# A change to a kernel

A Trainium2 kernel in raw Bass. Each change is traced through the code before it is run; then its result is given, and at the end why.

## The inputs

From the reference program:

~~~python
kernel_name = 'mk_prb_d2_jaxref_r8_25bf72'
~~~

The reference program's inputs, by name, type and shape:

~~~text
L0_attn_x: float32 [4, 256, 512]
L0_attn_Win: float32 [64, 512]
L0_attn_bin: float32 [64]
L0_attn_ln1_w: float32 [4, 64]
L0_attn_ln1_b: float32 [4, 64]
L0_attn_phz_re: float32 [4, 64]
L0_attn_phz_im: float32 [4, 64]
L0_attn_lc_re: float32 [4, 64]
L0_attn_lc_im: float32 [4, 64]
L0_attn_sc_lin: float32 [4, 64]
L0_attn_ln2_w: float32 [4, 64]
L0_attn_ln2_b: float32 [4, 64]
L0_attn_W1: float32 [4, 256, 64]
L0_attn_b1: float32 [4, 256]
L0_attn_W2: float32 [4, 64, 256]
L0_attn_b2: float32 [4, 64]
L0_attn_lnl_w: float32 [64]
L0_attn_lnl_b: float32 [64]
L0_attn_Wout: float32 [512, 64]
L0_attn_bout: float32 [512]
L0_ffn_gate_t: int32 [1792, 512]
L0_ffn_up_t: int32 [1792, 512]
L0_ffn_down_t: int32 [512, 1792]
L0_ffn_gate_s: float32 [1792]
L0_ffn_up_s: float32 [1792]
L0_ffn_down_s: float32 [512]
L1_attn_mask: int32 [512, 512]
L1_attn_weight: float32 [512, 512]
L1_attn_bias: float32 [512]
L1_ffn_U1: float32 [512, 128]
L1_ffn_V1: float32 [128, 2752]
L1_ffn_U2: float32 [1376, 128]
L1_ffn_V2: float32 [128, 512]
L1_ffn_b1: float32 [2752]
L1_ffn_b2: float32 [512]
~~~

## The kernel

This version passes the check below. Parts that the changes do not touch are left out, as marked.

~~~python
from contextlib import ExitStack
import concourse.bass as bass
from concourse import mybir
F32 = mybir.dt.float32
F32R = mybir.dt.float32r
F16 = mybir.dt.float16
I32 = mybir.dt.int32
ALU = mybir.AluOpType
ACT = mybir.ActivationFunctionType
AX = mybir.AxisListType
P = 128
NTOK, D = 1024, 512
NBLK = 2
BT = NTOK // NBLK
TPB = BT // P
KT = D // P
SEQ = 256
SPB = BT // SEQ
DEPTH, DIM, DFF = 4, 64, 256
FH = DFF // P
FF = 1792
FT = FF // P
INTER, RANK = 1376, 128
IT = -(-INTER // P)
MB = 32
EPS = 1e-5
SEED = 1597463007.0
# ... lines 28 to 58 stand in the diff
        for f in range(FT):
            slots += [[("gate", b, f)], [("up", b, f)]]
        for t in range(TPB):
# ... lines 62 to 135 stand in the diff
    def take(key, bank=None):
        nonlocal n
        if bank is None:
            n += n % RING == open_bank
            bank = n % RING
# ... lines 141 to 143 left out
    for step in order:
        kind = step[0]
        if kind in ("xt", "yt", "t1", "t3", "tf", "wo", "maskones", "gate", "up", "u1"):
# ... lines 147 to 152 left out
        elif kind == "w1":
            for half in range(FH):
                take((*step, half))
        elif kind == "hidden":
            take(("hgate", *step[1:]))
            take(("hup", *step[1:]))
        elif kind == "attn":
            take(step, RING + 1 if step[2] == 0 else None)
# ... lines 161 to 167 stand in the diff
    casts = [s[1:] for s in order if s[0] == "cast"]
    ternary = [c for c in casts if c[0] in ("gate", "up", "down")]
    general = [c for c in casts if c[0] in ("U1", "V1", "U2", "w", "V2")]
    source = {"gate": gate, "up": up, "down": down, "mask": mask, "w": weight}
    with ExitStack() as ctx:
        def sb(name, shape, dt=F32, at=ctx):
            return at.enter_context(nc.sbuf_tensor(name, shape, dt))
        def sem(name):
            return ctx.enter_context(nc.semaphore(name))
        def overlay(first, second):
            size = lambda group: sum(w * (2 if dt == F16 else 4) for _, w, dt in group)
            small, large = sorted((first, second), key=size)
            with ExitStack() as s:
                tiles = {n: s.enter_context(nc.sbuf_tensor(n, [P, w], dt)) for n, w, dt in small}
            tiles |= {n: ctx.enter_context(nc.sbuf_tensor(n, [P, w], dt)) for n, w, dt in large}
            return tiles
# ... lines 184 to 190 stand in the diff
        bc = sb("bc", [P, 4, D])
        row64 = sb("row64", [1, DEPTH + 1, DIM])
        r0 = overlay([("XT", KT * BT, F32), ("xh0", KT * BT, F16), ("xl0", KT * BT, F16)],
# ... lines 194 to 212 stand in the diff
        tmp = sb("tmp", [P, D])
# ... lines 214 to 221 stand in the diff
        msum = sb("msum", [P, KT * D // MB])
        m01 = sb("m01", [P, KT * D // MB])
        tile = lambda group, name, a: group[name][:].rearrange("p (a n) -> p a n", a=a)
        XT = tile(r0, "XT", KT)
        xh = [tile(r0, "xh0", KT), xb1[0][:]]
        xl = [tile(r0, "xl0", KT), xb1[1][:]]
        yh = [tile(r0, "yh0", KT), tile(r2, "yh1", KT)]
        yl = [tile(r0, "yl0", KT), tile(r2, "yl1", KT)]
        codes = {"gate": tile(r1, "gatew", FT), "up": tile(r1, "upw", FT), "down": tile(r3, "downw", FT)}
        hidh, hidl = tile(r2, "hidh", FT), tile(r2, "hidl", FT)
        acth, actl = tile(r2, "acth", 2), tile(r2, "actl", 2)
        lno = [tile(r4, f"lno{b}", TPB) for b in range(NBLK)]
# ... lines 234 to 247 stand in the diff
        DOWN_S, BOUT, BIAS1, BIAS2 = range(4)
# ... lines 249 to 255 stand in the diff
        xn_ready = sem("xn_ready")
        xt_hi, xt_lo = sem("xt_hi"), sem("xt_lo")
        yt_hi, yt_lo = sem("yt_hi"), sem("yt_lo")
        x_biased, y_biased = sem("x_biased"), sem("y_biased")
        codes_ready = sem("codes_ready")
        part_hi, part_lo = sem("part_hi"), sem("part_lo")
        masked = sem("masked")
        mask_on = sem("mask_on")
        silu_ready = sem("silu_ready")
        hid_ready = sem("hid_ready")
        hid_hi, hid_lo = sem("hid_hi"), sem("hid_lo")
        h_full = [sem(f"h_full{b}") for b in range(NBLK)]
        ln_ready = [sem(f"ln_ready{b}") for b in range(NBLK)]
        y_ready = [sem(f"y_ready{b}") for b in range(NBLK)]
        z_ready = [sem(f"z_ready{b}") for b in range(NBLK)]
        ff_ready = [sem(f"ff_ready{b}") for b in range(NBLK)]
        size_ready, rad_ready = sem("size_ready"), sem("rad_ready")
        tables_ready = sem("tables_ready")
        p_hi, p_lo, z_hi, z_lo = sem("p_hi"), sem("p_lo"), sem("z_hi"), sem("z_lo")
        out_ready, out_done = sem("out_ready"), sem("out_done")
# ... lines 276 to 282 stand in the diff
        def released(key):
            kind, b, *rest = key if len(key) > 1 else (*key, 0)
            at = b * TPB + (rest[0] if rest else 0) + 1
            return {
                "xt": lambda: (xt_hi, at),
                "yt": lambda: (yt_lo, at),
                "t1": lambda: (y_ready[b], 2 * rest[0] + 1),
                "t3": lambda: (y_ready[b], 2 * rest[0] + 2),
                "tf": lambda: (y_ready[b], 2 * DEPTH + 1),
# ... lines 292 to 317 left out
        def chunk_range(kind, i):
            c0, c1 = {"V1": V1_CHUNKS, "U2": U2_CHUNKS}[kind][i] if kind in ("V1", "U2") else \
                (i * D, (i + 1) * D)
            return c0, c1
        def unit(b, f):
            return b * FT + f
        def unit1(b, i):
            return NBLK * FT + b * IT + i
        rows_of = lambda i: min(P, INTER - i * P)
        ln_count = 2 * DEPTH + 1
# ... lines 328 to 337 stand in the diff
                    before = casts[n - NSTAGE]
                    if before in ternary:
                        sp.wait_ge(codes_ready, ternary.index(before) + 1)
                    elif before in general:
                        sp.wait_ge(part_lo, general.index(before) + 1)
                    else:
                        sp.wait_ge(masked, before[1] + 1)
                if kind in ("V1", "U2"):
                    c0, c1 = chunk_range(kind, i)
                    src = (v1 if kind == "V1" else u2)[:, c0:c1]
                elif kind in ("U1", "V2"):
                    src, c0, c1 = (u1 if kind == "U1" else v2), 0, D
                else:
                    src, c0, c1 = source[kind][i], 0, D
                dst = stage[:, n % NSTAGE, 0:c1 - c0]
                if kind not in ("gate", "up", "down", "mask"):
                    dst = dst.bitcast(F32)
# ... lines 355 to 360 stand in the diff
            for t in range(TPB, 2 * TPB):
                sp.dma_start(X[:, t, :], x[t]).then_inc(x_in[t], 16)
            for n in range(4, len(casts)):
                load(n)
            for t in range(NTOK // P):
                sp.wait_ge(out_ready, t + 1)
                sp.dma_start(out[t], X[:, t, :]).then_inc(out_done, 16)
            sp.wait_ge(out_done, 16 * (NTOK // P))
        @block.tensor
        def _(pe):
# ... lines 371 to 381 left out
            def low_rank_down(b, i):
                n = unit1(b, i)
                pe.wait_ge(hid_lo, n + 1)
                if i == 0:
                    if b == 0:
                        pe.wait_ge(part_lo, general.index(("U2", 0)) + 1)
                        pe.wait_ge(ln_ready[0], ln_count)
                    else:
                        pe.wait_ge(z_lo, 1)
                if b == 0 and i * RANK // D > 0:
                    pe.wait_ge(part_lo, general.index(("U2", i * RANK // D)) + 1)
                K, c = rows_of(i), slice(i * RANK, (i + 1) * RANK)
                mm = three_passes(banks[RING][:], [w[0:K, c] for w in split["U2"]],
                                  [a[0:K, n % 2, :] for a in (acth, actl)], i == 0, i == IT - 1)
                return mm.then_inc(full[RING] if i == IT - 1 else act_used, 1)
            pe.wait_ge(prm_in, 16)
            for step in order:
                kind = step[0]
                if kind in ("xt", "yt"):
                    layer = 0 if kind == "xt" else 1
                    transpose_tile(step, xn_ready, (layer * NBLK + step[1]) * TPB + step[2] + 1)
                elif kind == "win":
# ... lines 404 to 409 stand in the diff
                                      start=(t == 0 and k == 0), stop=False, skip_group_check=True)
                        mm = pe.matmul(h[b][:, t, :], col("ones", 0, P)[0:1, :], row64[0:1, DEPTH, :],
                                       start=False, stop=False, skip_group_check=True)
                    mm.then_inc(h_full[b], 1)
                elif kind in ("t1", "t3", "tf"):
                    b = step[1]
                    count = DEPTH * 2 + 1 if kind == "tf" else 2 * step[2] + (1 if kind == "t1" else 2)
                    wait_bank(pe, step)
                    pe.wait_ge(ln_ready[b], count)
# ... lines 419 to 422 left out
                elif kind == "z":
                    _, b, l = step
# ... lines 425 to 429 left out
                elif kind == "w1":
                    _, b, l = step
                    pe.wait_ge(y_ready[b], 2 * l + 2)
                    pe.wait_ge(w64_in, 16)
# ... lines 434 to 438 left out
                elif kind == "w2":
                    _, b, l = step
                    pe.wait_ge(ff_ready[b], FH * (l + 1))
# ... lines 442 to 449 left out
                elif kind == "wo":
                    _, b, t = step
                    wait_bank(pe, step)
                    pe.wait_ge(y_ready[b], 2 * DEPTH + 1)
                    pe.matmul(bank_of(step)[:], ymini[b][0:DIM, t * P:(t + 1) * P], woutt,
                              start=True, stop=True).then_inc(full_of(step), 1)
                elif kind in ("gate", "up"):
                    _, b, f = step
# ... lines 458 to 465 left out
                elif kind == "down":
                    _, b, t, q = step
# ... lines 468 to 482 left out
                elif kind == "maskones":
                    wait_bank(pe, step)
                    pe.wait_ge(masked, KT)
                    pe.matmul(bank_of(step)[:, 0:KT * D // MB], col("blockones", 0, P), msum[:],
                              start=True, stop=True).then_inc(full_of(step), 1)
                elif kind == "u1":
# ... lines 489 to 491 left out
                    pe.wait_ge(part_lo, general.index(("U1", 0)) + 1)
# ... lines 493 to 497 left out
                elif kind == "hidden":
                    _, b, i = step
                    if i == 0:
                        pe.wait_ge(p_lo, b + 1)
                    if b == 0:
                        pe.wait_ge(part_lo, general.index(("V1", (INTER + i * P + rows_of(i) - 1) // D)) + 1)
                    for key, off in ((("hgate", b, i), 0), (("hup", b, i), INTER)):
                        wait_bank(pe, key)
                        c = slice(off + i * P, off + i * P + rows_of(i))
                        three_passes(bank_of(key)[0:rows_of(i), :], [w[:, c] for w in split["V1"]],
                                     [ph, pl], True, True).then_inc(full_of(key), 1)
# ... lines 509 to 514 left out
                elif kind == "attn":
                    _, b, t = step
# ... lines 517 to 519 left out
                    if (b, t) == (0, 0):
                        pe.wait_ge(ln_ready[1], ln_count)
# ... lines 522 to 525 left out
                elif kind == "out":
                    _, b, t = step
# ... lines 528 to 533 left out
        def _(act):
            def hidden_hi(n):
                act.wait_ge(hid_ready, n + 1)
                if n < NBLK * FT:
                    if n == FT:
                        wait_full(act, ("down", 0, TPB - 1))
                    act.activation(hidh[:, n % FT, :], hid[:, n % 2, :], ACT.Copy).then_inc(hid_hi, 1)
                else:
                    b, i = divmod(n - NBLK * FT, IT)
                    K = rows_of(i)
                    if i >= 2:
                        act.wait_ge(act_used, b * (IT - 1) + i - 1)
                    act.activation(acth[0:K, n % 2, :], hid[0:K, n % 2, :], ACT.Copy).then_inc(hid_hi, 1)
            act.wait_ge(prm_in, 16)
            for step in order:
                kind = step[0]
                if kind == "xt":
                    _, b, t = step
                    if b == 1 and t == 0:
                        act.wait_ge(h_full[0], 1)
                        act.wait_ge(xt_lo, TPB)
                    wait_full(act, step)
                    src = bank_of(step)[:].rearrange("p (k n) -> p k n", k=KT)
# ... lines 557 to 563 stand in the diff
                    _, b, t = step
                    wait_full(act, step)
                    src = bank_of(step)[:].rearrange("p (k n) -> p k n", k=KT)
                    act.activation(yh[b][:, :, t * P:(t + 1) * P], src, ACT.Copy).then_inc(yt_hi, 1)
                elif kind == "t1":
                    _, b, l = step
                    wait_full(act, step)
                    act.activation(ymini[b], bank_of(step)[:], ACT.Silu, bias=col("ln1_b", l),
                                   scale=col("ln1_w", l)).then_inc(y_ready[b], 1)
                elif kind in ("t3", "tf"):
# ... lines 574 to 577 left out
                    act.activation(ymini[b][0:DIM, :], bank_of(step)[0:DIM, :], ACT.Identity,
                                   bias=c[0:DIM, :], scale=w[0:DIM, :]).then_inc(y_ready[b], 1)
                elif kind == "w1":
                    _, b, l = step
                    for half in range(FH):
                        key = (*step, half)
                        wait_full(act, key)
                        act.activation(yff[b][:, half, :], bank_of(key)[:], ACT.Silu,
                                       bias=col("b1", l * FH + half)).then_inc(ff_ready[b], 1)
                elif kind == "gate":
                    _, b, f = step
# ... lines 589 to 592 left out
                    act.activation(silu[:, n % 2, :], bank_of(step)[:], ACT.Silu,
                                   scale=col("gate_s", f)).then_inc(silu_ready, 1)
# ... lines 595 to 598 left out
                elif kind == "u1":
                    wait_full(act, step)
                    act.activation(ph, bank_of(step)[:], ACT.Copy).then_inc(p_hi, 1)
                elif kind == "hidden":
                    _, b, i = step
# ... lines 604 to 607 left out
                    act.activation(silu[0:K, n % 2, :], bank_of(("hgate", b, i))[0:K, :], ACT.Silu,
                                   bias=col("fb_gate", i)[0:K, :]).then_inc(silu_ready, 1)
                    if i >= 1:
                        hidden_hi(n - 1)
                elif kind == "hidden_end":
                    hidden_hi(unit1(step[1], IT - 1))
                elif kind == "zcopy":
                    wait_full(act, ("zsum", step[1]))
                    act.activation(zh, banks[RING][:], ACT.Copy).then_inc(z_hi, 1)
# ... lines 617 to 637 stand in the diff
                if kind == "stats":
                    _, layer, b, t = step
                    n = b * TPB + t
                    if layer == 0:
# ... lines 642 to 656 stand in the diff
                    dve.wait_ge(xt_hi, b * TPB + t + 1)
                    c = slice(t * P, (t + 1) * P)
                    emit(dve.tensor_tensor(xl[b][:, :, c], XT[:, :, c], xh[b][:, :, c], ALU.subtract), xt_lo)
                elif kind == "yt":
                    _, b, t = step
                    dve.wait_ge(yt_hi, b * TPB + t + 1)
                    c = slice(t * P, (t + 1) * P)
# ... lines 664 to 722 stand in the diff
                    _, what, i = step
                    landed(dve, step[1:])
                    c0, c1 = chunk_range(what, i)
                    src = stage[:, slot(step[1:]), 0:c1 - c0]
                    if what in codes:
                        emit(dve.tensor_copy(codes[what][:, i, :], src), codes_ready)
                    elif what == "mask":
                        nb = D // MB
                        emit(dve.tensor_reduce(msum[:, i * nb:(i + 1) * nb],
                                               src.rearrange("p (a n) -> p a n", n=MB), AX.X, ALU.add),
# ... lines 733 to 741 stand in the diff
                                wait_full(dve, ("wo", 1, TPB - 1))
                            nb = D // MB
                            on = m01[:, i * nb:(i + 1) * nb].unsqueeze(2).to_broadcast([P, nb, MB])
                            blocks = src.rearrange("p (a n) -> p a n", n=MB)
                            emit(dve.tensor_tensor(blocks, blocks, on, ALU.mult))
                        hi = split[what][0]
                        emit(dve.tensor_copy(hi[:, c0:c1], src), part_hi)
                elif kind == "maskones":
# ... lines 750 to 752 left out
                elif kind == "up":
                    _, b, f = step
# ... lines 755 to 762 left out
                elif kind == "down" and step[3] == DPIECES - 1:
                    _, b, t, _ = step
                    n = b * TPB + t
                    wait_full(dve, ("down", b, t))
                    if n == 0:
                        dve.wait_ge(bc_in, 16)
                    if t == 0:
                        dve.wait_ge(x_biased, TPB * (b + 1))
                    emit(dve.tensor_tensor(tmp[:], bank_of(("down", b, t))[:], bc[:, DOWN_S, :],
                                           ALU.mult), down_read)
                    emit(dve.tensor_tensor(X[:, n, :], X[:, n, :], tmp[:], ALU.add))
                elif kind == "wo":
                    _, b, t = step
# ... lines 776 to 782 left out
                elif kind == "hidden":
                    _, b, i = step
# ... lines 785 to 797 left out
                elif kind == "out":
                    _, b, t = step
                    n = b * TPB + t
                    dve.wait_ge(y_biased, n + 1)
                    wait_full(dve, ("attn", b, t))
                    emit(dve.tensor_tensor(X[:, n, :], X[:, n, :], bank_of(("attn", b, t))[:],
                                           ALU.add), out_ready)
        @block.gpsimd
        def _(pool):
            done = [0]
            def link(ins):
# ... lines 809 to 832 stand in the diff
                    for t in range(TPB):
                        n = b * TPB + t
                        pool.wait_ge(xn_ready, n + 1)
                        pool.tensor_tensor(X[:, n, :], X[:, n, :], bc[:, BOUT, :],
                                           ALU.add).then_inc(x_biased, 1)
                elif kind == "ybias":
                    b = step[1]
                    if b == 0:
                        link(pool.tensor_tensor(bc[:, BIAS1, :], bc[:, BIAS1, :], bc[:, BIAS2, :], ALU.add))
                    for t in range(TPB):
                        n = b * TPB + t
                        pool.wait_ge(xn_ready, NBLK * TPB + n + 1)
                        pool.tensor_tensor(X[:, n, :], X[:, n, :], bc[:, BIAS1, :],
                                           ALU.add).then_inc(y_biased, 1)
                elif kind == "up":
                    n = unit(step[1], step[2])
                    pool.wait_ge(hid_hi, n + 1)
                    pool.tensor_tensor(hidl[:, n % FT, :], hid[:, n % 2, :], hidh[:, n % FT, :],
                                       ALU.subtract).then_inc(hid_lo, 1)
                elif kind == "hidden":
# ... lines 853 to 855 left out
                    pool.tensor_tensor(actl[0:K, n % 2, :], hid[0:K, n % 2, :],
                                       acth[0:K, n % 2, :].bitcast(F32), ALU.subtract).then_inc(hid_lo, 1)
                elif kind == "cast" and step[1:] in general:
                    n = general.index(step[1:])
                    c0, c1 = chunk_range(*step[1:])
                    hi, lo = split[step[1]]
                    pool.wait_ge(part_hi, n + 1)
                    pool.tensor_tensor(lo[:, c0:c1], stage[:, slot(step[1:]), 0:c1 - c0].bitcast(F32),
                                       hi[:, c0:c1].bitcast(F32), ALU.subtract).then_inc(part_lo, 1)
def kernel(**inputs):
# ... lines 866 to 881 left out
    parts = {
# ... lines 883 to 887 left out
        "gate_s": tiles(tern["gate_s"], FT), "up_s": tiles(tern["up_s"], FT),
# ... lines 889 to 899 left out
    u2 = np.zeros((IT * P, RANK), np.float32)
    u2[:INTER] = low["U2"]
    def codes_in(m):
        return m.reshape(FT, P, KT, P).transpose(0, 3, 2, 1).reshape(FT, P, D)
    arrays = {
        "x": a["L0_attn_x"].reshape(NTOK // P, P, D),
        "gate": codes_in(tern["gate_t"]), "up": codes_in(tern["up_t"]),
        "down": tern["down_t"].T.reshape(FT, P, D),
        "mask": a["L1_attn_mask"].T.reshape(KT, P, D),
        "weight": a["L1_attn_weight"].T.reshape(KT, P, D),
        "v1": low["V1"],
# ... lines 911 to 917 stand in the diff
    }
    nc = bacc.Bacc("TRN2", target_bir_lowering=False, num_devices=1)
    feeds, args = {}, []
    for name, value in arrays.items():
        value = np.ascontiguousarray(value)
        feeds[f"in_{name}"] = value
        args.append(nc.dram_tensor(f"in_{name}", value.shape, mybir.dt.from_np(value.dtype),
                                   kind="ExternalInput").ap())
    out = nc.dram_tensor("out_x", (NTOK // P, P, D), F32, kind="ExternalOutput").ap()
# ... lines 927 to 929 left out
~~~

## The check

Each version is built for the chip and then run in the instruction-level simulator with its race detector on. The run must end, and the outputs must be finite and agree with the reference within bounds. A version can fail by a data race, a semaphore race, a deadlock, NaN or inf, wrong values, a read of memory that it has not written, or a refusal by the build. The simulator fills memory that was never written with NaN and refuses most reads of bytes that still belong to an earlier tile.

## Change 1, to the kernel above

~~~diff
--- before.py
+++ after.py
@@ -28,31 +28,35 @@
 NSTAGE = 6
 RING = 6
 DPIECES = 4
-COLS = {}
-_n = 0
-for _name, _w in (("ident", P), ("blockones", P), ("twoeye", DIM), ("ones", P), ("sign", 1),
-                  ("gate_s", FT), ("up_s", FT), ("ln1_w", DEPTH), ("ln1_b", DEPTH),
-                  ("re", DEPTH), ("im", DEPTH), ("lc_p", DEPTH), ("lc_q", DEPTH), ("scl", DEPTH),
-                  ("ln2_w", DEPTH), ("ln2_b", DEPTH), ("lnl_w", 1), ("lnl_b", 1),
-                  ("b1", DEPTH * FH), ("fb_gate", IT), ("fb_up", IT),
-                  ("win", KT * DIM), ("w2", DEPTH * FH * DIM)):
-    COLS[_name] = (_n, _n + _w)
-    _n += _w
-NCOL = _n
+EARLY = (("ident", P), ("sign", 1), ("gate_s", FT), ("up_s", FT), ("re", DEPTH), ("im", DEPTH),
+         ("lc_p", DEPTH), ("lc_q", DEPTH), ("scl", DEPTH), ("ln1_w", DEPTH), ("ln1_b", DEPTH),
+         ("ln2_w", DEPTH), ("ln2_b", DEPTH), ("lnl_w", 1), ("lnl_b", 1), ("b1", DEPTH * FH),
+         ("fb_gate", IT), ("fb_up", IT))
+LATE = (("win", KT * DIM), ("w2", DEPTH * FH * DIM), ("twoeye", DIM), ("ones", P), ("blockones", P))
+def columns(parts):
+    at, n = {}, 0
+    for name, width in parts:
+        at[name] = n
+        n += width
+    return at, n
+EARLY_AT, N_EARLY = columns(EARLY)
+LATE_AT, N_LATE = columns(LATE)
 def chunks_of(total):
     return [(c, min(c + D, total)) for c in range(0, total, D)]
 V1_CHUNKS = chunks_of(2 * INTER)
 U2_CHUNKS = chunks_of(IT * RANK)
 def build_order():
     def ln_big(layer, b):
-        return ([("stats", layer, b, t) for t in range(TPB)] + [("rstd", layer, b)]
+        return ([("stats", layer, b, t) for t in range(TPB)] + [("root", layer, b, 0, TPB)]
                 + [("norm", layer, b, t) for t in range(TPB)])
     def chain(b):
-        jobs = [[("win", b), ("ln", b)]]
+        jobs = [(0, [("win", b), ("ln", b)]), (LN_SLOTS, [("scale", b)])]
         for l in range(DEPTH):
-            jobs += [[("t1", b, l)], [("scan", b, l)], [("z", b, l), ("ln", b)],
-                     [("t3", b, l)], [("w1", b, l)], [("w2", b, l), ("ln", b)]]
-        jobs += [[("tf", b)], [("wo", b, 0), ("wo", b, 1)], [("wo", b, 2), ("wo", b, 3)]]
+            jobs += [(1, [("t1", b, l)]), (1, [("scan", b, l)]), (SCAN_SLOTS, [("z", b, l), ("ln", b)]),
+                     (LN_SLOTS, [("scale", b)]), (1, [("t3", b, l)]), (ACT_SLOTS, [("w1", b, l)]),
+                     (ACT_SLOTS, [("w2", b, l), ("ln", b)]), (LN_SLOTS, [("scale", b)])]
+        jobs += [(1, [("tf", b)]), (ACT_SLOTS, [("wo", b, 0), ("wo", b, 1)]),
+                 (1, [("wo", b, 2), ("wo", b, 3)])]
         return jobs
     slots = []
     for b in range(NBLK):
@@ -62,74 +66,77 @@
             slots += [[("down", b, t, q)] for q in range(DPIECES)]
     n_slots = len(slots)
     after = [[] for _ in slots]
-    up_at = lambda b, f: b * (n_slots // 2) + 2 * f + 1
+    first_b = n_slots // 2
+    up_at = lambda b, f: b * first_b + 2 * f + 1
     for f in range(FT):
         if f + 2 < FT:
             after[up_at(0, f) - 1].append(("cast", "gate", f + 2))
             after[up_at(0, f)].append(("cast", "up", f + 2))
         after[up_at(0, f)].append(("cast", "down", f))
+    for i in range(GROWTHS):
+        after[i // 2].append(("grow", i))
+    after[GROWTHS // 2].append(("lower",))
     pieces = ln_big(0, 1)
     for i, p in enumerate(pieces):
-        after[1 + i // 2].append(p)
+        after[3 + i // 2].append(p)
     for t in range(TPB):
-        after[6 + t].append(("xt", 1, t))
-    after[10].append(("xbias", 1))
+        after[8 + t].append(("xt", 1, t))
+    after[12].append(("xbias", 0))
+    after[16].append(("xbias", 1))
     last = {}
-    for b, start in ((0, 1), (1, 11)):
-        s = float(start)
-        step = CHAIN_STEP[b]
-        for job in chain(b):
-            i = min(int(s), n_slots - 1)
-            after[i] += job
-            last[b] = i
-            s += 1.0 if job[0][0] == "t1" else step
-    first_b = n_slots // 2
+    for b in range(NBLK):
+        s = CHAIN_START[b]
+        for distance, job in chain(b):
+            s += distance
+            after[int(s)] += job
+        last[b] = int(s)
     for k in range(KT):
-        after[first_b + 1 + k].append(("cast", "mask", k))
-    after[first_b + 6].append(("maskones",))
-    after[first_b + 7].append(("cast", "U1", 0))
-    gu_end = first_b + 2 * FT
+        after[first_b - 6 + k].append(("cast", "mask", k))
+    after[first_b - 1].append(("maskones",))
+    after[first_b + 1].append(("cast", "U1", 0))
     for i in range(len(V1_CHUNKS)):
-        after[gu_end + 1 + 2 * i].append(("cast", "V1", i))
-    assert last[0] + TPB + 1 < n_slots
-    order = ln_big(0, 0) + [("xt", 0, t) for t in range(TPB)]
-    order += [("cast", k, f) for f in range(2) for k in ("gate", "up")] + [("tables",), ("xbias", 0)]
+        after[up_at(1, 2 * i + 1) + 1].append(("cast", "V1", i))
+    for i in range(len(U2_CHUNKS)):
+        after[up_at(1, 2 * i + 1) - 1].append(("cast", "U2", i))
+    for k in range(KT):
+        after[min(last[1] + 1 + k, n_slots - 1)].append(("cast", "w", k))
+    order = [("seed",)]
+    for t in range(TPB):
+        order += [("stats", 0, 0, t), ("root", 0, 0, t, 1)]
+        if t:
+            order.append(("norm", 0, 0, t - 1))
+        if t > 1:
+            order.append(("cast", ("gate", "up")[t - 2], 0))
+    order += [("norm", 0, 0, TPB - 1)] + [("xt", 0, t) for t in range(TPB)]
+    order += [("cast", k, 1) for k in ("gate", "up")]
+    ln1 = ln_big(1, 0)
+    ln1_at = max(last[0], first_b - 1)
     for s in range(n_slots):
         order += slots[s] + after[s]
-        if s == max(last[0], first_b):
-            order += ln_big(1, 0)
-        elif last[0] + 1 <= s <= last[0] + TPB:
-            order.append(("yt", 0, s - last[0] - 1))
-        elif s == last[0] + TPB + 1:
-            order.append(("ybias", 0))
-    order += [("u1", 0), ("cast", "U2", 0)]
+        k = s - ln1_at
+        if 1 <= k <= 3:
+            order += ln1[3 * (k - 1):3 * k]
+        elif 4 <= k < 4 + TPB:
+            order.append(("yt", 0, k - 4))
+    assert ln1_at + 4 + TPB <= n_slots and last[1] < n_slots
+    order += [("u1", 0), ("cast", "V2", 0)]
+    ln1 = ln_big(1, 1)
     for i in range(IT):
         order.append(("hidden", 0, i))
-        if i < 2:
-            order.append(("cast", "U2", 1 + i))
-        elif i < 2 + KT:
-            order.append(("cast", "w", i - 2))
-        elif i == 2 + KT:
-            order.append(("cast", "V2", 0))
-        if i == 0:
-            order += ln_big(1, 1)
-        elif i <= TPB:
-            order += [("yt", 1, i - 1)]
-        elif i == TPB + 1:
-            order += [("ybias", 1)]
-    for b in range(NBLK):
-        if b:
-            order += [("hidden", b, i) for i in range(IT)]
-        else:
-            order.append(("attn", 0, 0))
-        order += [("hidden_end", b), ("attn", b, 1), ("zcopy", b)]
-        if b == 0:
-            order.append(("u1", 1))
-        order += [("out", b, 0), ("out", b, 1), ("attn", b, 2), ("out", b, 2), ("attn", b, 3), ("out", b, 3)]
-        if b == 0:
-            order.append(("attn", 1, 0))
+        if i < 5:
+            order += ln1[2 * i:2 * i + 2]
+        elif i < 5 + TPB:
+            order += [("yt", 1, i - 5)]
+    order += [("attn", 0, 0), ("hidden_end", 0), ("attn", 0, 1), ("zcopy", 0), ("ybias", 0)]
+    order += [("u1", 1), ("out", 0, 0), ("out", 0, 1), ("attn", 0, 2), ("out", 0, 2), ("attn", 0, 3),
+              ("out", 0, 3)]
+    order += [("hidden", 1, i) for i in range(IT)]
+    order += [("attn", 1, 0), ("ybias", 1), ("hidden_end", 1), ("attn", 1, 1), ("zcopy", 1)]
+    order += [("out", 1, 0), ("out", 1, 1), ("attn", 1, 2), ("out", 1, 2), ("attn", 1, 3), ("out", 1, 3)]
     return order
-CHAIN_STEP = {0: 3.1, 1: 2.8}
+CHAIN_START = (5.0, 8.0)
+LN_SLOTS, SCAN_SLOTS, ACT_SLOTS = 2.0, 2.2, 1.6
+GROWTHS = SEQ.bit_length() - 1
 def place_psum(order):
     where, turns, n = {}, [0] * (RING + 2), 0
     open_bank = None
@@ -161,7 +168,7 @@
         elif kind == "hidden_end":
             take(("zsum", step[1]), RING)
     return where
-def two_layers(nc: bass.Bass, x, gate, up, down, mask, weight, v1, u2, u1, v2, params, wide64,
+def two_layers(nc: bass.Bass, x, gate, up, down, mask, weight, v1, u2, u1, v2, params, params2, wide64,
                rows, rows64, out):
     order = build_order()
     psum_at = place_psum(order)
@@ -184,7 +191,7 @@
         X = sb("X", [P, NTOK // P, D])
         XN = sb("XN", [P, TPB, D])
         stage = sb("stage", [P, NSTAGE, D], I32)
-        prm = sb("prm", [P, NCOL])
+        early, late = sb("early", [P, N_EARLY]), sb("late", [P, N_LATE])
         w64 = sb("w64", [DIM, DEPTH * DFF + D])
         w1t = w64[:, 0:DEPTH * DFF].rearrange("p (l f) -> p l f", l=DEPTH)
         woutt = w64[:, DEPTH * DFF:]
@@ -194,19 +201,20 @@
                      [("yh0", KT * BT, F32R), ("yl0", KT * BT, F32R)])
         xb1 = [sb(n, [P, KT, BT], F16) for n in ("xh1", "xl1")]
         r1 = overlay([("gatew", FT * D, F16), ("upw", FT * D, F16)],
-                     [("V1h", 2 * INTER, F32R), ("V1l", 2 * INTER, F32R)])
+                     [("V1h", FT * D // 2, F32R), ("V1l", FT * D // 2, F32R)])
         r2 = overlay([("hidh", FT * BT, F16), ("hidl", FT * BT, F16)],
                      [("yh1", KT * BT, F32R), ("yl1", KT * BT, F32R),
                       ("acth", 2 * BT, F32R), ("actl", 2 * BT, F32R)])
         r3 = overlay([("downw", FT * D, F16)],
-                     [("U2h", IT * RANK, F32R), ("U2l", IT * RANK, F32R)])
+                     [("V2h", D, F32R), ("V2l", D, F32R), ("ph", BT, F32R), ("pl", BT, F32R),
+                      ("zh", BT, F32R), ("zl", BT, F32R)])
+        U2h, U2l = sb("U2h", [P, IT * RANK], F32R), sb("U2l", [P, IT * RANK], F32R)
         mini = []
         for b in range(NBLK):
             mini += [(f"lno{b}", TPB * P, F32), (f"ymini{b}", BT, F32), (f"uscan{b}", BT, F32),
                      (f"yff{b}", FH * BT, F32)]
         r4 = overlay(mini + [("rot", DEPTH * 2 * (SEQ + 1), F32)],
-                     [("Wh", KT * D, F32R), ("Wl", KT * D, F32R), ("V2h", D, F32R), ("V2l", D, F32R),
-                      ("ph", BT, F32R), ("pl", BT, F32R), ("zh", BT, F32R), ("zl", BT, F32R)])
+                     [("Wh", KT * D, F32R), ("Wl", KT * D, F32R)])
         U1h, U1l = sb("U1h", [P, KT * RANK], F32R), sb("U1l", [P, KT * RANK], F32R)
         silu = sb("silu", [P, 2, BT])
         hid = sb("hid", [P, 2, BT])
@@ -214,8 +222,10 @@
         st = sb("st", [P, TPB, 6])
         mv = sb("mv", [P, TPB, 2])
         mvs = [sb(f"mvs{b}", [P, TPB, 2]) for b in range(NBLK)]
-        nv, ny, na = (sb(n, [P, TPB]) for n in ("nv", "ny", "na"))
-        rot_t = sb("rot_t", [P, DEPTH, 2, SEQ // 2])
+        var = [sb(f"var{i}", [P, TPB]) for i in range(NBLK + 1)]
+        root = [sb(f"root{i}", [P, TPB]) for i in range(NBLK + 1)]
+        cen = sb("cen", [P, TPB, DIM])
+        powers = sb("powers", [P, 2, TPB])
         pz = sb("pz", [P, 8, DEPTH])
         scan0 = sb("scan0", [P, DEPTH])
         rad = sb("rad", [P, DEPTH])
@@ -234,14 +244,16 @@
         ymini = [r4[f"ymini{b}"][:] for b in range(NBLK)]
         uscan = [r4[f"uscan{b}"][:] for b in range(NBLK)]
         yff = [tile(r4, f"yff{b}", FH) for b in range(NBLK)]
+        rot_t = r4["yff0"][:].rearrange("p (l c t) -> p l c t", l=DEPTH, c=2)
         rot = r4["rot"][:].rearrange("p (l c t) -> p l c t", l=DEPTH, c=2)
         Wh, Wl = tile(r4, "Wh", KT), tile(r4, "Wl", KT)
         split = {"U1": (U1h[:], U1l[:]), "V1": (r1["V1h"][:], r1["V1l"][:]),
-                 "U2": (r3["U2h"][:], r3["U2l"][:]), "V2": (r4["V2h"][:], r4["V2l"][:]),
+                 "U2": (U2h[:], U2l[:]), "V2": (r3["V2h"][:], r3["V2l"][:]),
                  "w": (r4["Wh"][:], r4["Wl"][:])}
-        ph, pl, zh, zl = (r4[n][:] for n in ("ph", "pl", "zh", "zl"))
+        ph, pl, zh, zl = (r3[n][:] for n in ("ph", "pl", "zh", "zl"))
         def col(name, i=0, n=1):
-            return prm[:, COLS[name][0] + i:COLS[name][0] + i + n]
+            tile, at = (early, EARLY_AT[name]) if name in EARLY_AT else (late, LATE_AT[name])
+            return tile[:, at + i:at + i + n]
         ident, twoeye = col("ident", 0, P), col("twoeye", 0, DIM)
         winT = col("win", 0, KT * DIM).rearrange("p (k d) -> p k d", k=KT)
         w2T = col("w2", 0, DEPTH * FH * DIM).rearrange("p (l h d) -> p l h d", l=DEPTH, h=FH)
@@ -249,7 +261,7 @@
         banks = [ctx.enter_context(nc.psum_tensor(f"bank{i}", [P, D], F32)) for i in range(RING + 2)]
         h = [banks[RING + b][:, 0:TPB * DIM].rearrange("p (t d) -> p t d", t=TPB) for b in range(NBLK)]
         x_in = [sem(f"x_in{t}") for t in range(NTOK // P)]
-        prm_in, w64_in, bc_in, row64_in = sem("prm_in"), sem("w64_in"), sem("bc_in"), sem("row64_in")
+        prm_in, late_in, w64_in, bc_in, row64_in = sem("prm_in"), sem("late_in"), sem("w64_in"), sem("bc_in"), sem("row64_in")
         stage_in = [sem(f"stage_in{i}") for i in range(NSTAGE)]
         full = [sem(f"psum_full{i}") for i in range(RING + 2)]
         dve_chain, pool_chain = sem("dve_chain"), sem("pool_chain")
@@ -276,7 +288,8 @@
         down_read = sem("down_read")
         wo_added = [sem(f"wo_added{b}") for b in range(NBLK)]
         act_used = sem("act_used")
-        rot_seed = sem("rot_seed")
+        var_ready = [sem(f"var_ready{i}") for i in range(NBLK + 1)]
+        root_ready = [sem(f"root_ready{i}") for i in range(NBLK + 1)]
         def wait_full(eng, key):
             bank, turn = psum_at[key]
             eng.wait_ge(full[bank], turn)
@@ -328,10 +341,10 @@
         block = ctx.enter_context(nc.Block())
         @block.sync
         def _(sp):
-            for t in range(TPB):
+            sp.dma_start(X[:, 0, :], x[0]).then_inc(x_in[0], 16)
+            sp.dma_start(early[:], params).then_inc(prm_in, 16)
+            for t in range(1, TPB):
                 sp.dma_start(X[:, t, :], x[t]).then_inc(x_in[t], 16)
-                if t == 1:
-                    sp.dma_start(prm[:], params).then_inc(prm_in, 16)
             def load(n):
                 kind, i = casts[n]
                 if n >= NSTAGE:
@@ -355,6 +368,7 @@
                 sp.dma_start(dst, src).then_inc(stage_in[n % NSTAGE], 16)
             for n in range(4):
                 load(n)
+            sp.dma_start(late[:], params2).then_inc(late_in, 16)
             sp.dma_start(w64[:], wide64).then_inc(w64_in, 16)
             sp.dma_start(row64[:], rows64).then_inc(row64_in, 16)
             sp.dma_start(bc[:], rows.partition_broadcast(P)).then_inc(bc_in, 16)
@@ -404,6 +418,7 @@
                     b = step[1]
                     pe.wait_ge(xt_hi, TPB * (b + 1))
                     pe.wait_ge(row64_in, 16)
+                    pe.wait_ge(late_in, 16)
                     for t in range(TPB):
                         for k in range(KT):
                             pe.matmul(h[b][:, t, :], XT[:, k, t * P:(t + 1) * P], winT[:, k, :],
@@ -557,7 +572,7 @@
                     c = slice(t * P, (t + 1) * P)
                     act.activation(xh[b][:, :, c], src, ACT.Copy)
                     act.activation(XT[:, :, c], src, ACT.Copy).then_inc(xt_hi, 1)
-                elif kind == "tables":
+                elif kind == "seed":
                     act.wait_ge(size_ready, 1)
                     act.activation(rad[:], pz[:, 1, :], ACT.Tanh).then_inc(rad_ready, 1)
                 elif kind == "yt":
@@ -617,21 +632,11 @@
         @block.vector
         def _(dve):
             counts = {}
-            def emit(ins, signal=dve_chain):
+            def emit(ins, signal=dve_chain, hold=True):
                 counts[id(signal)] = counts.get(id(signal), 0) + 1
                 ins.then_inc(signal, 1)
-                dve.wait_ge(signal, counts[id(signal)])
-            def inverse_root(y, v, n):
-                emit(dve.tensor_scalar(y.bitcast(I32), v.bitcast(I32), -0.5, SEED, ALU.mult, ALU.add))
-                for _ in range(3):
-                    emit(dve.scalar_tensor_tensor(out=na[:, :n], in0=y, scalar=-0.5, in1=y,
-                                                  op0=ALU.mult, op1=ALU.mult))
-                    emit(dve.tensor_tensor(na[:, :n], na[:, :n], v, ALU.mult))
-                    emit(dve.scalar_tensor_tensor(out=y, in0=na[:, :n], scalar=1.5, in1=y,
-                                                  op0=ALU.add, op1=ALU.mult))
-            def deviations(mv):
-                emit(dve.tensor_scalar(nv[:], mv[:, :, 1], EPS, None, ALU.add))
-                inverse_root(ny[:], nv[:], TPB)
+                if hold:
+                    dve.wait_ge(signal, counts[id(signal)])
             mini_norms = [0] * NBLK
             for step in order:
                 kind = step[0]
@@ -642,15 +647,19 @@
                         dve.wait_ge(x_in[n], 16)
                     emit(dve.bn_stats(st[:, t, :], X[:, n, :]))
                     emit(dve.bn_aggr(mv[:, t, :], st[:, t, :]))
-                elif kind == "rstd":
-                    deviations(mv)
+                elif kind == "root":
+                    t, n = step[3:]
+                    emit(dve.tensor_scalar(var[NBLK][:, t:t + n], mv[:, t:t + n, 1], EPS, None, ALU.add),
+                         var_ready[NBLK])
                 elif kind == "norm":
                     _, layer, b, t = step
                     n = b * TPB + t
+                    dve.wait_ge(root_ready[NBLK], t + 1 if (layer, b) == (0, 0) else
+                                TPB + layer * NBLK + b)
                     before = layer * NBLK + b - 1
                     if before >= 0:
                         wait_full(dve, ("yt" if before >= NBLK else "xt", before % NBLK, t))
-                    emit(dve.tensor_scalar(XN[:, t, :], X[:, n, :], mv[:, t, 0:1], ny[:, t:t + 1],
+                    emit(dve.tensor_scalar(XN[:, t, :], X[:, n, :], mv[:, t, 0:1], root[NBLK][:, t:t + 1],
                                            ALU.subtract, ALU.mult), xn_ready)
                 elif kind == "xt":
                     _, b, t = step
@@ -664,59 +673,46 @@
                     src = bank_of(step)[:].rearrange("p (k n) -> p k n", k=KT)
                     emit(dve.tensor_tensor(yl[b][:, :, c], src, yh[b][:, :, c].bitcast(F32),
                                            ALU.subtract), yt_lo)
-                elif kind == "tables":
-                    re, im = col("re", 0, DEPTH), col("im", 0, DEPTH)
-                    s2, size, inv, zero, re1, q, c0 = (pz[:, i, :] for i in range(7))
-                    dve.wait_ge(prm_in, 16)
-                    emit(dve.tensor_tensor(s2, re, re, ALU.mult))
-                    emit(dve.tensor_tensor(q, im, im, ALU.mult))
-                    emit(dve.tensor_tensor(s2, s2, q, ALU.add))
-                    emit(dve.tensor_scalar(zero, s2, 0.0, None, ALU.is_equal))
-                    emit(dve.tensor_tensor(nv[:, 0:DEPTH], s2, zero, ALU.add))
-                    emit(dve.tensor_tensor(re1, re, zero, ALU.add))
-                    inverse_root(inv, nv[:, 0:DEPTH], DEPTH)
-                    emit(dve.tensor_tensor(size, s2, inv, ALU.mult), size_ready)
-                    emit(dve.tensor_tensor(rot[:, :, 0, 1], re1, inv, ALU.mult))
-                    emit(dve.scalar_tensor_tensor(out=rot[:, :, 1, 1], in0=im, scalar=-1.0, in1=inv,
-                                                  op0=ALU.mult, op1=ALU.mult))
-                    emit(dve.memset(rot[:, :, 0, 0:1], 1.0))
-                    emit(dve.memset(rot[:, :, 1, 0:1], 0.0))
-                    emit(dve.tensor_tensor(c0, rot[:, :, 0, 1], col("lc_p", 0, DEPTH), ALU.mult))
-                    emit(dve.scalar_tensor_tensor(out=q, in0=rot[:, :, 1, 1], scalar=col("sign"),
-                                                  in1=col("lc_q", 0, DEPTH), op0=ALU.mult, op1=ALU.mult))
-                    emit(dve.tensor_tensor(scan0[:], c0, q, ALU.add), rot_seed)
+                elif kind == "lower":
+                    dve.wait_ge(tables_ready, 1)
+                    emit(dve.tensor_copy(rot[DIM:P, :, 0, :], rot[DIM:P, :, 1, :]))
                 elif kind == "ln":
                     b = step[1]
                     k = mini_norms[b]
                     mini_norms[b] += 1
                     dve.wait_ge(h_full[b], k + 1)
                     for t in range(TPB):
-                        emit(dve.bn_stats(st[:, t, :], h[b][:, t, :]))
+                        emit(dve.bn_stats(st[:, t, :], h[b][:, t, :]), hold=t == TPB - 1)
                     for t in range(TPB):
-                        emit(dve.bn_aggr(mvs[b][:, t, :], st[:, t, :]))
-                    deviations(mvs[b])
-                    twice = k % 2 == 0 and k < 2 * DEPTH
-                    for t in range(TPB):
-                        src, dst = h[b][:, t, :], lno[b][:, t, 0:DIM]
-                        if twice:
-                            src = src.unsqueeze(1).to_broadcast([P, 2, DIM])
-                            dst = lno[b][:, t, :].rearrange("p (c d) -> p c d", c=2)
-                        emit(dve.tensor_scalar(dst, src, mvs[b][:, t, 0:1], ny[:, t:t + 1],
-                                               ALU.subtract, ALU.mult),
-                             ln_ready[b] if t == TPB - 1 else dve_chain)
+                        emit(dve.bn_aggr(mvs[b][:, t, :], st[:, t, :]), hold=t == TPB - 1)
+                    emit(dve.tensor_scalar(var[b][:], mvs[b][:, :, 1], EPS, None, ALU.add), var_ready[b])
+                elif kind == "scale":
+                    b = step[1]
+                    k = mini_norms[b] - 1
+                    mean = mvs[b][:, :, 0:1].to_broadcast([P, TPB, DIM])
+                    emit(dve.tensor_tensor(cen[:], h[b], mean, ALU.subtract))
+                    dve.wait_ge(root_ready[b], k + 1)
+                    if k % 2 == 0 and k < 2 * DEPTH:
+                        src = cen[:].unsqueeze(2).to_broadcast([P, TPB, 2, DIM])
+                        dst = lno[b].rearrange("p t (c d) -> p t c d", c=2)
+                        by = root[b][:].unsqueeze(2).unsqueeze(3).to_broadcast([P, TPB, 2, DIM])
+                    else:
+                        src, dst = cen[:], lno[b][:, :, 0:DIM]
+                        by = root[b][:].unsqueeze(2).to_broadcast([P, TPB, DIM])
+                    emit(dve.tensor_tensor(dst, src, by, ALU.mult), ln_ready[b])
                 elif kind == "scan":
                     _, b, l = step
                     y = ymini[b].rearrange("p (s t) -> p s t", s=SPB)
                     u = uscan[b].rearrange("p (s t) -> p s t", s=SPB)
                     turn = rot[:, l, 0, 0:SEQ].unsqueeze(1).to_broadcast([P, SPB, SEQ])
                     if l == 0:
-                        dve.wait_ge(tables_ready, 1)
                         dve.wait_ge(rad_ready, 1)
                     dve.wait_ge(y_ready[b], 2 * l + 1)
                     emit(dve.tensor_tensor(y, y, turn, ALU.mult))
                     for s in range(SPB):
                         emit(dve.tensor_tensor_scan(u[:, s, :], rad[:, l:l + 1].to_broadcast([P, SEQ]),
-                                                    y[:, s, :], scan0[:, l:l + 1], ALU.mult, ALU.add))
+                                                    y[:, s, :], scan0[:, l:l + 1], ALU.mult, ALU.add),
+                             hold=s == SPB - 1)
                     emit(dve.scalar_tensor_tensor(out=y, in0=u, scalar=col("scl", l), in1=turn,
                                                   op0=ALU.mult, op1=ALU.mult), z_ready[b])
                 elif kind == "cast":
@@ -733,9 +729,9 @@
                              masked)
                     else:
                         src = src.bitcast(F32)
-                        if what == "V1" and i == 0:
-                            wait_full(dve, ("up", 1, FT - 1))
-                        if what == "U2" and i == 0:
+                        if what == "V1":
+                            wait_full(dve, ("up", 1, 2 * i + 1))
+                        if what == "V2":
                             wait_full(dve, ("down", 1, TPB - 1))
                         if what == "w":
                             if i == 0:
@@ -809,24 +805,58 @@
                 done[0] += 1
                 ins.then_inc(pool_chain, 1)
                 pool.wait_ge(pool_chain, done[0])
+            link(pool.memset(powers[:, 0, :], -0.5))
+            link(pool.memset(powers[:, 1, :], 0.5))
+            rooted = [0] * NBLK + [0]
+            def inverse_root(i, t=0, n=TPB):
+                rooted[i] += 1
+                pool.wait_ge(var_ready[i], rooted[i])
+                pool.tensor_tensor(root[i][:, t:t + n], var[i][:, t:t + n], powers[:, 0, t:t + n],
+                                   ALU.pow).then_inc(root_ready[i], 1)
             for step in order:
                 kind = step[0]
-                if kind == "tables":
-                    pool.wait_ge(rot_seed, 1)
-                    n = 1
-                    while n < SEQ:
-                        known, grown = rot[:, :, :, 1:n + 1], rot[:, :, :, n + 1:2 * n + 1]
-                        part = rot_t[:, :, :, 0:n]
-                        nth = lambda c: rot[:, :, c:c + 1, n:n + 1].to_broadcast([P, DEPTH, 2, n])
-                        link(pool.tensor_tensor(grown, known, nth(0), ALU.mult))
-                        link(pool.tensor_tensor(part, known, nth(1), ALU.mult))
-                        link(pool.tensor_tensor(grown[:, :, 0, :], grown[:, :, 0, :], part[:, :, 1, :],
-                                                ALU.subtract))
-                        link(pool.tensor_tensor(grown[:, :, 1, :], grown[:, :, 1, :], part[:, :, 0, :],
-                                                ALU.add))
-                        n *= 2
-                    pool.tensor_copy(rot[DIM:P, :, 0, :], rot[DIM:P, :, 1, :]).then_inc(tables_ready, 1)
-                    pool.wait_ge(tables_ready, 1)
+                if kind == "seed":
+                    re, im = col("re", 0, DEPTH), col("im", 0, DEPTH)
+                    s2, size, inv, zero, re1, im1, c0, c1 = (pz[:, i, :] for i in range(8))
+                    pool.wait_ge(prm_in, 16)
+                    link(pool.tensor_tensor(s2, re, re, ALU.mult))
+                    link(pool.tensor_tensor(c0, im, im, ALU.mult))
+                    link(pool.tensor_tensor(s2, s2, c0, ALU.add))
+                    pool.tensor_tensor(size, s2, powers[:, 1, :], ALU.pow).then_inc(size_ready, 1)
+                elif kind == "grow" and step[1] == 0:
+                    pool.wait_ge(size_ready, 1)
+                    link(pool.tensor_scalar(zero, s2, 0.0, None, ALU.is_equal))
+                    link(pool.tensor_tensor(re1, re, zero, ALU.add))
+                    link(pool.tensor_tensor(zero, s2, zero, ALU.add))
+                    link(pool.tensor_tensor(inv, zero, powers[:, 0, :], ALU.pow))
+                    link(pool.tensor_scalar(im1, im, -1.0, None, ALU.mult))
+                    link(pool.tensor_tensor(rot[:, :, 0, 1], re1, inv, ALU.mult))
+                    link(pool.tensor_tensor(rot[:, :, 1, 1], im1, inv, ALU.mult))
+                    link(pool.memset(rot[:, :, 0, 0:1], 1.0))
+                    link(pool.memset(rot[:, :, 1, 0:1], 0.0))
+                    link(pool.tensor_tensor(c0, rot[:, :, 0, 1], col("lc_p", 0, DEPTH), ALU.mult))
+                    link(pool.tensor_scalar(c1, col("lc_q", 0, DEPTH), col("sign"), None, ALU.mult))
+                    link(pool.tensor_tensor(c1, rot[:, :, 1, 1], c1, ALU.mult))
+                    link(pool.tensor_tensor(scan0[:], c0, c1, ALU.add))
+                if kind == "grow":
+                    n = 1 << step[1]
+                    known, grown = rot[:, :, :, 1:n + 1], rot[:, :, :, n + 1:2 * n + 1]
+                    part = rot_t[:, :, :, 0:n]
+                    nth = lambda c: rot[:, :, c:c + 1, n:n + 1].to_broadcast([P, DEPTH, 2, n])
+                    link(pool.tensor_tensor(grown, known, nth(0), ALU.mult))
+                    link(pool.tensor_tensor(part, known, nth(1), ALU.mult))
+                    link(pool.tensor_tensor(grown[:, :, 0, :], grown[:, :, 0, :], part[:, :, 1, :],
+                                            ALU.subtract))
+                    last = pool.tensor_tensor(grown[:, :, 1, :], grown[:, :, 1, :], part[:, :, 0, :],
+                                              ALU.add)
+                    if step[1] == GROWTHS - 1:
+                        last.then_inc(tables_ready, 1)
+                    else:
+                        link(last)
+                elif kind == "root":
+                    inverse_root(NBLK, *step[3:])
+                elif kind == "ln":
+                    inverse_root(step[1])
                 elif kind == "xbias":
                     b = step[1]
                     pool.wait_ge(bc_in, 16)
@@ -911,7 +941,8 @@
         "u2": u2.reshape(IT, P, RANK).transpose(1, 0, 2).reshape(P, IT * RANK),
         "u1": low["U1"].reshape(KT, P, RANK).transpose(1, 0, 2).reshape(P, KT * RANK),
         "v2": low["V2"],
-        "params": np.concatenate([parts[n] for n in COLS], axis=1),
+        "params": np.concatenate([parts[n] for n, _ in EARLY], axis=1),
+        "params2": np.concatenate([parts[n] for n, _ in LATE], axis=1),
         "wide64": np.concatenate([A["W1"].transpose(2, 0, 1).reshape(DIM, DEPTH * DFF), A["Wout"].T], axis=1),
         "rows": np.stack([tern["down_s"], A["bout"], a["L1_attn_bias"], low["b2"]]),
         "rows64": np.concatenate([A["b2"], A["bin"][None]])[None],
~~~

### Trace

1. Hunks in order.
 - `COLS` becomes `EARLY`/`LATE`; `prm` becomes SBUF tiles `early` and `late`, the second on `late_in`.
 - `build_order`: `rstd`→`root`, new `scale`, `grow`, `lower`, `seed`; xt/xbias/cast/chain slots moved; `CHAIN_START = (5.0, 8.0)`.
 - Signature gains `params2`.
 - Overlays: `V1h/V1l` widened, V2/ph/pl/zh/zl moved to r3, U2 on its own, `rot_t` laid over `yff0`.
 - New tiles `var`, `root`, `cen`, `powers`; new semaphores `var_ready`, `root_ready`; `rot_seed` gone.
 - Sync: X[0], then `early`, X tiles 1 to 3, four casts, `late`.
 - PE `win` also waits `late_in`.
 - ACT `tables`→`seed`.
 - DVE: `emit` has `hold`; `root`, `norm`, `lower`, `ln`/`scale`, `scan` and the V1/V2 waits change.
 - Pool: roots by `ALU.pow`, `seed`, `grow`.
 - Host: two parameter arrays.

2. Columns. Are all old names still placed? The 23 names of `COLS` appear once each, 18 in `EARLY` and 5 in `LATE`. Host arrays concatenate in the same order as the offsets. The `late` columns are read by PE for win, w2, ones, twoeye and blockones. The printed first such reader, `win`, waits `late_in` 16, and later PE instructions follow that wait. Closed.

3. Space, in bytes per partition.
 - X 16384, XN 8192, stage 12288: 36864.
 - early+late 1313 columns, 5252: 42116. w64 6144: 48260. bc 8192: 56452. row64 1280: 57732.
 - r0 16384: 74116. xb1 8192: 82308. r1 28672: 110980. r2 28672: 139652. r3 max(14336, 12288): 153988. U2 pair 11264: 165252.
 - r4: two minis of 2560 words plus rot 2056 words, 28704: 193956.
 - U1, silu, hid, 4096 each: 206244. tmp 2048: 208292. msum and m01 512: 208804. Small tiles including cen about 1504: 210308.
 The Trainium skill's SBUF page gives about 208 KiB usable. The total fits by about 2,500 bytes, before any padding of small tiles.

4. Overlays. `V1h` chunk i covers at most 2048 bytes, within code rows 2i and 2i+1 of 1024 bytes each, and the cast waits `("up", 1, 2 * i + 1)`; gate of that f precedes up on PE. V2 waits for the last `down`, the last reader of `downw`. `rot_t` is 4·2·128 = 1024 words, the size of `yff0`. Could ACT write `yff[0]` while Pool grows? The first w1 needs y_ready from t3, which follows the scan, which follows `lower`, which waits `tables_ready` on the last growth. Closed.

5. Growth. `GROWTHS` = 9-1 = 8. Trip 0: n=1, known 1:2, grown 2:3. Trip 4: n=16, grown 17:33. Trip 7: n=128, grown 129:257, the end of 257 columns. Each operation is linked, and the last posts `tables_ready`. `lower` sits in slot 4, after growths 6 and 7 in slot 3. No fault there.

6. Root handshakes. Layer 0, block 0 posts `var_ready[NBLK]` 1..4 and norm t waits `root_ready` t+1. Block 1 waits 4+0+1 = 5, layer 1 waits 6 and 7. Pool makes the fifth root when it reaches the single `root` of block 1. Mini norms: the k-th `scale` waits k+1, one root per `ln`. Is root rewritten under a reader? Pool waits for `var_ready`, posted after DVE held on the previous scale. Counts agree. The skill does not say whether Pool takes `ALU.pow`.

7. `hold=False`: four bn_stats post `dve_chain` and the last one holds on the total, which needs all four; bn_aggr and the scans are held the same way.

8. Slot arithmetic. Each block has 28 gate/up slots and 16 down slots, so `n_slots` = 88 and `first_b` = 44. A layer advances 1+1+2.2+2+1+1.6+1.6+2 = 12.4. The chain is 2+49.6+3.6 = 55.2 long. Ends: 60 and 63. `ln1_at` = 60, 60+8 ≤ 88, so both assertions hold.

9. Does each chain start after its xt tiles? Block 0: xt(0,0..3) stand before slot 0 and win(0) is at slot 5. Sound. Block 1: `after[8 + t].append(("xt", 1, t))` puts the tiles in slots 8, 9, 10, 11. The chain begins at `s = CHAIN_START[b]` = 8.0, and its first job is `(0, [("win", b), ("ln", b)])`. Distance 0 puts it in slot 8. The tail of slot 8 is therefore xt(1,0), t1(0,0), win(1), ln(1). The tiles xt(1,1), xt(1,2) and xt(1,3) follow in slots 9 to 11.

10. What does PE do at win(1)? The branch says `pe.wait_ge(xt_hi, TPB * (b + 1))`, which is 8. `xt_hi` is posted once per xt tile, by `act.activation(XT[:, :, c], src, ACT.Copy).then_inc(xt_hi, 1)`; the `xh` copy posts nothing. Before win(1), PE has reached xt(0,0..3) and xt(1,0), so the value can rise to 5. ACT's copy of xt(1,1) starts with `wait_full(act, step)`, and that bank is filled by `transpose_tile(step, xn_ready, ...)` on PE in slot 9, behind the wait. PE waits for 8, and posts 6, 7 and 8 require PE to pass it.

11. Can another line release it? The body of `transpose_tile` is left out, but the call stands inside PE's loop over `order`, at the xt step. One engine's instruction stream has a single program counter, so a later transpose cannot be reached past a wait. No other printed line posts `xt_hi`. The old placing was 6..9 with a start of 11, which explains why the wait once passed. DVE is caught as well: ln(1) in slot 8 waits `h_full[1]` ≥ 1, posted by win(1). Finding: a cycle of waits, on any timing.

12. Anything earlier? The stop comes at slot 8. Up to there:
 - `pool.wait_ge(size_ready, 1)` follows Pool's own post in `seed`.
 - ACT at xt(1,0) waits `h_full[0]`, which win(0) in slot 5 posts, and `xt_lo` 4.
 - norm of block 1 in slots 5 to 7 waits root 5, issued in slot 5.
 - t1 of block 0 follows `scale` in slot 7.
 None of these shows a race or an unwritten read.

13. Weighing. The tile sum fits, the overlays are guarded and the new handshakes count out. The one remaining doubt is whether the build takes `ALU.pow` on Pool, which would come first but rests on no printed line. The cycle at win(1) is certain on every schedule: `xt_hi` stops at 5 where 8 is demanded. The forecast is a deadlock.

Verdict before the run: it deadlocks (chance of passing: 3 in 100).

### Result

The version deadlocked.

~~~text
DeadlockException: Deadlock detected!
simulate(): machine quiescent with 20 timeline(s) still parked — deadlock:
  core 0 I-106: parked on SemWait { wait: SyncWait { sync_type: semaphore, id: 136, ant_name: Some("codes_ready"), wait_mode: sem_ge_imm, wait_value: Some(18), wait_reg: None }, receive_overhead_ns: 0 }
  core 0 I-2045: parked on SemWait { wait: SyncWait { sync_type: semaphore, id: 123, ant_name: Some("psum_full4"), wait_mode: sem_ge_imm, wait_value: Some(3), wait_reg: None }, receive_overhead_ns: 8 }
  core 0 I-2575: parked on SemWait { wait: SyncWait { sync_type: semaphore, id: 146, ant_name: Some("h_full1"), wait_mode: sem_ge_imm, wait_value: Some(1), wait_reg: None }, receive_overhead_ns: 7 }
[cut]
~~~

## Trying a fix

Step 10 found it: DVE's `h_full1` ≥ 1 is ln(1) behind the stuck win(1), and SP's `codes_ready` 18 is slot 9's first cast. `psum_full4` ≥ 3 is likely ACT at xt(1,1); the rest is cut. Block 1's chain must start after slot 11's tile; its start alone moves.

~~~diff
--- before.py
+++ after.py
@@ -135,5 +135,5 @@
     order += [("out", 1, 0), ("out", 1, 1), ("attn", 1, 2), ("out", 1, 2), ("attn", 1, 3), ("out", 1, 3)]
     return order
-CHAIN_START = (5.0, 8.0)
+CHAIN_START = (5.0, 12.0)
 LN_SLOTS, SCAN_SLOTS, ACT_SLOTS = 2.0, 2.2, 1.6
 GROWTHS = SEQ.bit_length() - 1
~~~

win(1) in slot 12 follows all four xt(1,t) steps, so `xt_hi` can reach 8 before PE waits on it. The chain of 55.2 slots then ends in slot 67, below 88; `ln1_at` stays 60 and the weight casts move to slots 68 to 71, after the last wo. Tile sizes do not change. The remaining risk is a race or wrong value past slot 8, which the first run never reached, above all in left-out lines. Chance of passing: 85 in 100.

The patched version passed the check.

The run confirms that win(1) must follow all of block 1's transposes, and that nothing behind it fails the check; the patched version was not run on a chip. The patch cures the cycle. It gives up four slots of the start that the change asked for: block 1's chain begins at 12.0. By the order of the appends, 11.0 would also break this cycle, since `after[11]` takes the tile first (not run).

## Why change 1 failed

A wait must not precede, on its own engine, work that its increments depend on. The rule comes from the code: PE waits for a total to which transposes later in its own loop contribute. Before the change, xt slots 6 to 9 and a chain start of 11 kept these lines safe. A chip would hang likewise, since each engine runs one instruction stream.

The trace in hindsight. Steps 9 and 10 decided it, and step 11 closed the loop although the body of `transpose_tile` is left out; its call in PE's loop was enough. The recount of the columns (1313), the tile sum (210308 bytes) and the chain length (55.2) agrees. Step 6 left `ALU.pow` on Pool open; the patched version keeps it and passes, which settles the build and the simulator, not the chip. The space doubt of step 3 is settled for the build in the same way. The trace named no second fault, and the run showed none.

To carry over. When a software pipeline's start slots are retimed, list for each wait which of the increments that it needs depend, directly or through other engines, on work placed later on the waiting engine itself. Here the `win` of a block must stand after all `TPB` of that block's `xt` steps: ACT posts `xt_hi`, but only after PE's transposes.
